# A change to a kernel

A Trainium2 kernel in raw Bass. Each change is traced through the code before it is run; then its result is given, and at the end why.

## The inputs

From the reference program:

~~~python
kernel_name = 'mk_flamingo_gated_d1_seqx_r4_d6f9ee'
~~~

The reference program's inputs, by name, type and shape:

~~~text
x: float32 [16, 100, 512]
ctx_512: float32 [16, 361, 128]
g_xattn: float32 [1]
g_ffn: float32 [1]
L0_xattn_Wq: float32 [512, 512]
L0_xattn_Wkv_expand: float32 [1024, 128]
L0_xattn_Wout: float32 [512, 512]
L0_ffn_router_w: float32 [512, 8]
L0_ffn_gate_w: float32 [8, 512, 1024]
L0_ffn_up_w: float32 [8, 512, 1024]
L0_ffn_down_w: float32 [8, 1024, 512]
~~~

## The kernel

This version passes the check below. Parts that the changes do not touch are left out, as marked.

~~~python
from contextlib import ExitStack
import concourse.bass as bass
from concourse import mybir
F32 = mybir.dt.float32
F32R = mybir.dt.float32r
BF16 = mybir.dt.bfloat16
I32 = mybir.dt.int32
ALU = mybir.AluOpType
ACT = mybir.ActivationFunctionType
AX = mybir.AxisListType
P = 128
BANK = 512
# ... lines 13 to 15 left out
class Signal:
    def __init__(self, sem, per, credit=0):
        self.sem, self.per, self.credit = sem, per, credit
    def after(self, turn, count):
        return turn * self.per + (self.credit + count)
class Chain:
    def __init__(self, eng, sem, per):
        self.eng, self.sem, self.per = eng, sem, per
        self.turn, self.base, self.count = 0, 0, 0
    def begin(self, turn, base):
# ... lines 26 to 35 left out
def flamingo_block(nc, x, ctx, g_xattn, g_ffn, Wq, Wkv, Wout, router_w, gate_w, up_w, down_w, out):
    B, S, H = x.shape
    L = ctx.shape[2]
    E, _, I = gate_w.shape
    HD = 32
    NH = H // HD
    T = B * S
    KC = H // P
    CB = 4
    NCH = B // CB
    CT = CB * S
    HP = P // HD
    NT = CB * KC
# ... lines 49 to 56 left out
    NJ = 4
# ... lines 58 to 65 stand in the diff
    xf = x.rearrange("b s d -> (b s) d")
# ... lines 67 to 70 left out
    x2_rows = nc.dram_tensor("x2_rows", [T, H], F32, kind="Internal").ap()
# ... lines 72 to 74 left out
    with st:
        def sb(name, shape, dt):
            return st.enter_context(nc.sbuf_tensor(name, shape, dt))
        def sem(name):
            return st.enter_context(nc.semaphore(name))
        ident = sb("ident", [P, P], F32)
        eye = sb("eye", [P, P], BF16)
        mask = sb("mask", [P, S], BF16)
        before = sb("before", [P, S], BF16)
        ones = sb("ones", [P, S], BF16)
        rev_e = sb("rev_e", [P, E], F32)
        tanh_x = sb("tanh_x", [P, 1], F32)
# ... lines 87 to 95 left out
        wo_hi = sb("wo_hi", [P, KC, H], F32R)
        wo_lo = sb("wo_lo", [P, KC, H], F32R)
# ... lines 98 to 108 left out
        qT = sb("qT", [P, KC, CT], F32)
        v = sb("v", [P, CB, NH, HD], F32)
# ... lines 111 to 119 stand in the diff
        x1 = sb("x1", [P, CB, XW], F32)
        x2 = sb("x2", [P, CB, H], F32)
# ... lines 122 to 128 left out
        norm1, norm2 = NormBuffers("norm1"), NormBuffers("norm2")
# ... lines 130 to 147 left out
        u_slot = sb("u_slot", [P, 1], I32)
# ... lines 149 to 157 stand in the diff
        idx_now = sb("idx_now", [P, TT], I32)
# ... lines 159 to 167 left out
        h_f = qT[:, 0:2, 0:CAP]
        wq_raw = raw[:, 0, 0:2, :].rearrange("p a b -> p (a b)").rearrange("p (o i) -> p o i", o=KC)
# ... lines 170 to 176 stand in the diff
                self.batches = slice(first, stop)
                self.scale, self.slot_i, self.tok_i = (b[stop - first < CB] for b in (scales, slots, toks))
# ... lines 179 to 186 left out
                self.rank = self.rank_from[first].rearrange("p (i e) -> p i e", e=E)
# ... lines 188 to 196 stand in the diff
        small_loaded = sem("small_loaded")
# ... lines 198 to 201 left out
        w_turned, w_hi_done, w_lo_done = sem("w_turned"), sem("w_hi_done"), sem("w_lo_done")
# ... lines 203 to 209 left out
        x_lo_done = Signal(sem("x_lo_done"), CB)
        cT_ready = Signal(sem("cT_ready"), 1, 1)
        c_hi_done = Signal(sem("c_hi_done"), 1)
# ... lines 213 to 226 stand in the diff
        ao_hi_done = Signal(sem("ao_hi_done"), CB)
        ao_lo_done = Signal(sem("ao_lo_done"), CB)
        y_ready = Signal(sem("y_ready"), CB, 1)
        x1_done = Signal(sem("x1_done"), CB, 2)
        ln2_ready = Signal(sem("ln2_ready"), 1)
        x2_done = Signal(sem("x2_done"), CB)
# ... lines 233 to 238 left out
        hot_done = Signal(sem("hot_done"), 1)
# ... lines 240 to 246 stand in the diff
        wait_passed, pe_wait_passed = sem("wait_passed"), sem("pe_wait_passed")
# ... lines 248 to 270 left out
        CONSTS = 20
# ... lines 272 to 278 stand in the diff
            sp.dma_start(gates[:, 0:1], g_xattn.rearrange("(a b) -> a b", a=1).to_broadcast([P, 1])).then_inc(small_loaded, 16)
            sp.dma_start(gates[:, 1:2], g_ffn.rearrange("(a b) -> a b", a=1).to_broadcast([P, 1])).then_inc(small_loaded, 16)
            sp.dma_start(router[:], router_w.rearrange("(k p) e -> p k e", p=P)).then_inc(small_loaded, 16)
            sp.dma_start(wkv_raw, Wkv.rearrange("(r p) l -> p r l", p=P)).then_inc(wkv_loaded, 16)
            sp.dma_start(wo_raw, Wout.rearrange("(o p) i -> p o i", p=P)).then_inc(wo_loaded, 16)
            def load_chunk(c):
# ... lines 285 to 287 left out
                sp.dma_start(ctx_t[0:S], ctx_chunk[bass.ds(c, 1)].rearrange("c s i d -> (c s) i d")).then_inc(ctx_loaded.sem, 16)
            def load_residual(c, i):
                sp.wait_ge(x1_done.sem, x1_done.after(c, i - 1))
                sp.dma_start(xr[0:S, i % 2, :], xf[bass.ds(c * CT + i * S, S), :]).then_inc(xr_loaded[i % 2].sem, 16)
# ... lines 292 to 301 stand in the diff
                if load_next:
# ... lines 303 to 340 left out
        def _(pool):
# ... lines 342 to 371 left out
                           allow_small_or_imprecise_dtypes=True).then_inc(consts, 1)
# ... lines 373 to 379 stand in the diff
            def normalise(dst, src, ln, i):
                return nc.gpsimd.tensor_scalar(dst[0:S, i, :], src[0:S, i, 0:H], ln.rstd[0:S, i:i + 1],
                                               ln.shift[0:S, i:i + 1], ALU.mult, ALU.add)
            def normalise_tokens(c, i):
                if i == 0:
                    pool.wait_ge(ln1_ready.sem, ln1_ready.after(c, 1))
                    pool.sem_inc(wait_passed, 1)
                normalise(xn, xt, norm1, i).then_inc(xn_done.sem, 1)
# ... lines 388 to 394 stand in the diff
                pool.wait_ge(slots_done.sem, slots_done.after(c, part.number + 1))
                pool.sem_inc(wait_passed, 1)
# ... lines 397 to 402 left out
            def attend(c, first, last):
# ... lines 404 to 406 left out
                for n in range(NT):
# ... lines 408 to 414 stand in the diff
# ... lines 415 to 420 left out
            for i in range(CB):
# ... lines 422 to 429 stand in the diff
            with pool.Fori(0, NCH - 2) as c:
                attend(c + 1, False, False)
            attend(NCH - 1, False, True)
            pool.wait_ge(tok_scattered.sem, tok_scattered.after(NCH - 1, 0))
# ... lines 434 to 462 left out
            def wait_sent(u):
                pool.wait_ge(rows_sent.sem, rows_sent.after(u, 16 * TT))
                pool.sem_inc(unit_sent.sem, 1)
# ... lines 466 to 472 stand in the diff
# ... lines 473 to 499 left out
        def _(act):
            def copy(dst, src):
                return nc.scalar.activation(dst, src, ACT.Copy)
            for s in (exp_done, silu_done, h_hi_done):
                act.sem_inc(s.sem, s.credit)
            def split_weights(n):
# ... lines 506 to 512 stand in the diff
            def split_context(c, bank=misc_b):
                act.wait_ge(cT_ready.sem, cT_ready.after(c, 1))
# ... lines 515 to 525 stand in the diff
            def keep_values(c, i):
                act.wait_ge(v_ready.sem, v_ready.after(c, i + 1))
                copy(v[0:S, i].rearrange("p h d -> p (h d)"), turn_b[i % 2][0:S, :]).then_inc(v_done.sem, 1)
# ... lines 529 to 535 stand in the diff
                     bank[:, 0:KC * S].rearrange("p (k s) -> p k s", k=KC)).then_inc(x2T_copied.sem, 1)
# ... lines 537 to 572 stand in the diff
# ... lines 573 to 582 left out
            for i in range(CB):
                split_token(0, i, first_token_b[i])
# ... lines 585 to 596 stand in the diff
            attend(NCH - 1, False, True)
# ... lines 598 to 642 left out
        def _(dve):
# ... lines 644 to 646 left out
            def lo_part(dst, src, hi):
                return nc.vector.tensor_tensor(dst, src, hi.bitcast(F32), ALU.subtract)
            def norm_step(ln, part, b=slice(0, CB)):
# ... lines 650 to 675 left out
            NORM_STEPS = 16
            for s in (pT_copied, x1_done, rank_used, h_done, h_lo_done, g_lo_done, rows_done, *w_lo):
                dve.sem_inc(s.sem, s.credit)
            def split_weights(n):
# ... lines 680 to 683 left out
                lo_part(lo, weight_b[n][:], hi).then_inc(w_lo_done, 1)
            def stats(c, i):
                if i == 0:
# ... lines 687 to 693 stand in the diff
            def split_context(c, bank=misc_b):
                dve.wait_ge(c_hi_done.sem, c_hi_done.after(c, 1))
                lo_part(c_lo[:], bank[:, 0:CT], c_hi[:]).then_inc(c_lo_done.sem, 1)
# ... lines 697 to 710 stand in the diff
                hi, lo = (gu_hi[:, s, w], gu_lo[:, s, w]) if w < 2 else (dn_hi[:, s], dn_lo[:, s])
                lo_part(lo, raw[:, s, w, :].rearrange("p (k n) -> p k n", k=KC if w < 2 else JC), hi).then_inc(w_lo[w].sem, 1)
            def choose(c, part, k):
# ... lines 714 to 743 left out
            CHOOSE_STEPS = 10
            def place(c, part, k):
# ... lines 746 to 759 left out
                else:
                    dve.sem_inc(rank_used.sem, 1)
            PLACE_STEPS = 6
# ... lines 763 to 777 stand in the diff
# ... lines 778 to 780 left out
                    dve.sem_inc(ln1_ready.sem, 1)
# ... lines 782 to 834 stand in the diff
                elif not first:
# ... lines 836 to 854 left out
            with dve.Fori(0, NCH - 2) as c:
                chain.begin(c + 1, done)
                attend(c + 1, False, False)
# ... lines 858 to 864 stand in the diff
                    choose(NCH - 1, part0, k - 7)
                norm_step(norm2, k, part1.batches)
            dve.wait_ge(x2_done.sem, x2_done.after(NCH - 1, CB // 2))
# ... lines 868 to 960 left out
        def _(pe):
            def three(dst, a, b, first, last):
                nc.tensor.matmul(dst, a[0], b[0], start=first, stop=False)
                nc.tensor.matmul(dst, a[0], b[1], start=False, stop=False)
                return nc.tensor.matmul(dst, a[1], b[0], start=False, stop=last)
# ... lines 966 to 968 left out
            def turn_weights(n):
# ... lines 970 to 974 left out
                elif n == 9:
                    pe.wait_ge(x_lo_done.sem, x_lo_done.after(0, 1))
                for o in range(4):
                    src = (wq_raw[:, o, n * P:(n + 1) * P] if n < 4 else wkv_raw[:, (n - 4) * 4 + o, :] if n < 6 else
# ... lines 979 to 1011 stand in the diff
                    ins = three(bank, (wkv_hi[:, r], wkv_lo[:, r]), (c_hi[:], c_lo[:]), True, True)
                else:
                    pe.wait_ge(x_lo_done.sem, x_lo_done.after(c, CB))
                    for k in range(KC):
                        ins = three(bank, (wq_hi[:, k, r], wq_lo[:, k, r]), (x_hi[:, k, :], x_lo[:, k, :]), k == 0, k == KC - 1)
                ins.then_inc(kq_ready.sem, 1)
            def values(c, i):
                if i < 2:
                    pe.wait_ge(pT_copied.sem, pT_copied.after(c, 0))
                else:
                    pe.wait_ge(v_done.sem, v_done.after(c, i - 1))
# ... lines 1023 to 1038 stand in the diff
                    pe.wait_ge(v_done.sem, v_done.after(c, CB - 1 + n))
                else:
                    pe.wait_ge(pT_copied.sem, pT_copied.after(c, n - 1))
                for h in range(HP):
                    ins = nc.tensor.transpose(turn_b[n % 2][0:S, h * S:(h + 1) * S], pn[0:S, n % DEEP, h, :], ident[0:S, 0:S])
# ... lines 1044 to 1060 stand in the diff
                pe.wait_ge(x2_done.sem, x2_done.after(c, i + 1))
                if bank is misc_b:
                    if i:
                        pe.wait_ge(x2T_copied.sem, x2T_copied.after(c, i))
                    elif last:
                        pe.wait_ge(rank_used.sem, rank_used.after(c, 0))
                    else:
                        pe.wait_ge(c_lo_done.sem, c_lo_done.after(c + 2, 1))
                for k in range(KC):
                    ins = nc.tensor.transpose(bank[:, k * S:(k + 1) * S], x2[0:S, i, k * P:(k + 1) * P], ident[0:S, 0:S])
                ins.then_inc(x2T_ready.sem, 1)
            def route(c):
                pe.wait_ge(x2T_copied.sem, x2T_copied.after(c, CB))
                for k in range(KC):
                    for i in range(CB):
                        ins = nc.tensor.matmul(whole.logits[i * HD:(i + 1) * HD, :], router_wide[:, k, :],
                                               x2T[:, k, i * S:(i + 1) * S], start=k == 0, stop=k == KC - 1,
                                               tile_position=(0, i * HD), skip_group_check=True)
# ... lines 1079 to 1086 left out
            def turn_logits(c):
                pe.wait_ge(ex_t_done.sem, ex_t_done.after(c, 1))
                pe.sem_inc(pe_wait_passed, 1)
                nc.tensor.transpose(whole.turned, ex_t[:], ident[:]).then_inc(ex_ready.sem, 1)
            def rank(c, part):
                pe.wait_ge(hot_done.sem, hot_done.after(c, part.number + 1))
                nc.tensor.matmul(part.rank_from[part.first], before[0:S, :], hot[0:S, part.batches].rearrange("p i e -> p (i e)"),
                                 start=True, stop=False, skip_group_check=True)
                for i in range(part.first, part.stop - 1):
                    nc.tensor.matmul(part.rank_from[i + 1], ones[0:S, :],
                                     hot[0:S, i:i + 1, :].to_broadcast([S, part.stop - 1 - i, E]), start=False, stop=False,
                                     skip_group_check=True)
                for i in range(part.first, part.stop):
                    ins = nc.tensor.matmul(part.total, ones[0:S, :], hot[0:S, i, :], start=False,
                                           stop=i == part.stop - 1, skip_group_check=True)
                ins.then_inc(rank_ready.sem, 1)
            def find(part):
                pe.wait_ge(in_unit_done, part.number + 1)
                for i in range(part.first, part.stop):
                    for t in range(TT):
                        ins = nc.tensor.matmul(found_b[0:TR, t:t + 1], in_unit[0:S, i, t, :], tok_less[0:S, i:i + 1],
                                               start=i == 0 and t == 0, stop=i == CB - 1, skip_group_check=True)
# ... lines 1109 to 1151 stand in the diff
            for i in range(CB):
# ... lines 1153 to 1155 left out
            for t in range(2 * KC):
                keys_or_queries(0, t)
# ... lines 1158 to 1165 stand in the diff
            attend(NCH - 1, False, True)
            pe.wait_ge(rank_used.sem, rank_used.after(NCH - 1, 0))
# ... lines 1168 to 1251 left out
~~~

## The check

Each version is built for the chip and then run in the instruction-level simulator with its race detector on. The run must end, and the outputs must be finite and agree with the reference within bounds. A version can fail by a data race, a semaphore race, a deadlock, NaN or inf, wrong values, a read of memory that it has not written, or a refusal by the build. The simulator fills memory that was never written with NaN and refuses most reads of bytes that still belong to an earlier tile.

## Change 1, to the kernel above

~~~diff
--- before.py
+++ after.py
@@ -58,8 +58,6 @@
     JW = I // NJ
     JC = JW // P
     DEEP = 3
-    SOONER = 2
-    SPARE_FROM = 14
     KEEP = HP + 2
     XW = H + 8
     assert L == P and H == KC * P and CB * S <= BANK and JW * KC == JC * H == 1024
@@ -111,9 +109,9 @@
         pr = sb("pr", [P, 2, HP, S], F32)
         pn = sb("pn", [P, DEEP, HP, S], F32)
         pT = sb("pT", [P, KEEP, HP, S], F32)
-        nmx = sb("nmx", [P, DEEP, HP], F32)
-        tot = sb("tot", [P, DEEP, HP], F32)
-        inv = sb("inv", [P, DEEP, HP], F32)
+        nmx = sb("nmx", [P, HP, KC], F32)
+        tot = sb("tot", [P, HP, KC], F32)
+        inv = sb("inv", [P, HP, KC], F32)
         ao_hi = sb("ao_hi", [P, KC, S], F32R)
         ao_lo = sb("ao_lo", [P, KC, S], F32R)
         xr = sb("xr", [P, 2, H], F32)
@@ -149,9 +147,9 @@
         u_count = sb("u_count", [P, 1], F32)
         more_units = sb("more_units", [P, 1], I32)
         units = sb("units", [1, 2 * UNITS_MAX], I32)
-        staging = sb("staging", [P, max(2 * 3 * 1024, KC * CB * HP * S)], F32)
-        raw = staging[:, 0:2 * 3 * 1024].rearrange("p (s w n) -> p s w n", s=2, w=3)
-        keys_b = staging[:, 0:KC * CB * HP * S].rearrange("p (m i j s) -> p m i j s", m=KC, i=CB, j=HP)
+        staging = sb("staging", [P, 2 * 3 * 1024], F32)
+        raw = staging[:].rearrange("p (s w n) -> p s w n", s=2, w=3)
+        kT = staging[:, 2 * 3 * 1024 - KC * CT:].rearrange("p (m t) -> p m t", m=KC)
         gu_hi = sb("gu_hi", [P, 2, 2, KC, JW], F32R)
         gu_lo = sb("gu_lo", [P, 2, 2, KC, JW], F32R)
         idx_next = sb("idx_next", [P, TT], I32)
@@ -170,7 +168,7 @@
         wo_raw = x2[:]
         wkv_raw = raw[:, 0, 2, :].rearrange("p (r l) -> p r l", l=L)
         banks = [st.enter_context(nc.psum_tensor(f"bank{i}", [P, BANK], F32)) for i in range(8)]
-        score_b, turn_b, out_b, misc_b = banks[0:3], banks[3:5], banks[5:7], banks[7]
+        score_b, turn_b, out_b, misc_b = banks[0:4], banks[4:6], banks[6], banks[7]
         class Part:
             def __init__(self, number, first, stop, bank):
                 self.number, self.first, self.stop, self.count = number, first, stop, stop - first
@@ -188,9 +186,8 @@
         whole = Part(0, 0, CB, misc_b)
         last_parts = Part(0, 0, CB // 2, misc_b), Part(1, CB // 2, CB, turn_b[1])
         weight_b = banks[0:6] + banks[4:8]
-        first_token_b, first_context_b = (banks[7], banks[0], banks[2], banks[3]), banks[6]
-        token_b = misc_b, out_b[1], misc_b, out_b[1]
-        last_row_b, found_b = banks[0:4], out_b[0]
+        first_token_b, first_context_b = (banks[7], *banks[1:4]), banks[6]
+        last_row_b, found_b = banks[0:4], turn_b[0]
         in_unit = pT[:].rearrange("p a j s -> p (a j s)")[:, 0:CB * CAP].rearrange("p (i t q) -> p i t q", i=CB, t=TT)
         gate_b, up_b, y_b, xT_b = banks[0:2], banks[2:4], banks[4:6], banks[6:8]
         wq_loaded, wo_loaded, wkv_loaded = sem("wq_loaded"), sem("wo_loaded"), sem("wkv_loaded")
@@ -213,14 +210,13 @@
         c_lo_done = Signal(sem("c_lo_done"), 1)
         kq_ready = Signal(sem("kq_ready"), 2 * KC)
         kq_done = Signal(sem("kq_done"), 2 * KC)
-        keys_zeroed = sem("keys_zeroed")
         v_ready = Signal(sem("v_ready"), CB)
         v_done = Signal(sem("v_done"), CB)
-        s_ready = Signal(sem("s_ready"), NT)
+        s_ready = Signal(sem("s_ready"), CB)
         max_done = Signal(sem("max_done"), NT)
-        exp_done = Signal(sem("exp_done"), NT, DEEP)
+        exp_done = Signal(sem("exp_done"), NT, HP)
         inv_done = Signal(sem("inv_done"), NT)
-        probs = Signal(sem("probs"), NT, DEEP)
+        probs = Signal(sem("probs"), NT, HP)
         pT_ready = Signal(sem("pT_ready"), NT, DEEP)
         pT_copied = Signal(sem("pT_copied"), NT, NT)
         o_ready = Signal(sem("o_ready"), CB, 1)
@@ -240,7 +236,8 @@
         rank_ready = Signal(sem("rank_ready"), 1)
         rank_used = Signal(sem("rank_used"), 1, 2)
         slots_done = Signal(sem("slots_done"), 1)
-        rows_stored = Signal(sem("rows_stored"), 32, 16)
+        x1_stored = Signal(sem("x1_stored"), 16, 16)
+        x2_stored = Signal(sem("x2_stored"), 16, 16)
         tok_scattered = Signal(sem("tok_scattered"), 16 * (CB + 1), 16 * 3)
         dve_chain = sem("dve_chain")
         rows_known = sem("rows_known")
@@ -272,7 +269,8 @@
         block = st.enter_context(nc.Block())
         @block.sync
         def _(sp):
-            sp.sem_inc(rows_stored.sem, rows_stored.credit)
+            sp.sem_inc(x1_stored.sem, x1_stored.credit)
+            sp.sem_inc(x2_stored.sem, x2_stored.credit)
             sp.dma_start(xt[0:S], x_chunk[0]).then_inc(xt_loaded.sem, 16)
             sp.dma_start(ctx_t[0:S], ctx_chunk[0]).then_inc(ctx_loaded.sem, 16)
             sp.dma_start(wq_raw, Wq.rearrange("(o p) i -> p o i", p=P)).then_inc(wq_loaded, 16)
@@ -292,10 +290,10 @@
             def store_x1(c):
                 sp.wait_ge(x1_done.sem, x1_done.after(c, CB))
                 sp.dma_start(x1_rows[bass.ds(c * CT, CT), 0:H].rearrange("(i s) d -> s i d", s=S), x1[0:S, :, 0:H]
-                             ).then_inc(rows_stored.sem, 16)
+                             ).then_inc(x1_stored.sem, 16)
             def store_x2(c):
                 sp.wait_ge(x2_done.sem, x2_done.after(c, CB))
-                sp.dma_start(x2_rows[bass.ds(c * CT, CT), :].rearrange("(i s) d -> s i d", s=S), x2[0:S]).then_inc(rows_stored.sem, 16)
+                sp.dma_start(x2_rows[bass.ds(c * CT, CT), :].rearrange("(i s) d -> s i d", s=S), x2[0:S]).then_inc(x2_stored.sem, 16)
             def rows_of_chunk(c, load_next):
                 for i in range(2, CB):
                     load_residual(c, i)
@@ -373,7 +371,6 @@
             nc.gpsimd.iota(first_rows[:, 0:1], [[0, 1]], base=0, channel_multiplier=1).then_inc(consts, 1)
             nc.gpsimd.iota(first_rows[:, 1:2], [[0, 1]], base=0, channel_multiplier=SLOTS).then_inc(consts, 1)
             pool.wait_ge(consts, CONSTS)
-            nc.gpsimd.memset(staging[:, 3 * 1024:], 0.0).then_inc(keys_zeroed, 1)
             nc.gpsimd.dma_start(token_table.rearrange("(p n) o -> p (n o)", p=P), empty[:]).then_inc(tok_scattered.sem, 16)
             nc.gpsimd.dma_start(unit_table[0:E, :], first_rows[:]).then_inc(tok_scattered.sem, 16)
             nc.gpsimd.dma_start(unit_table[E:UNITS_MAX, :], first_rows[0:UNITS_MAX - E, :]).then_inc(tok_scattered.sem, 16)
@@ -388,7 +385,7 @@
             def normalise_rows(c, i):
                 if i == 0:
                     pool.wait_ge(ln2_ready.sem, ln2_ready.after(c, 1))
-                    pool.wait_ge(rows_stored.sem, rows_stored.after(c, 0))
+                    pool.wait_ge(x2_stored.sem, x2_stored.after(c, 0))
                     pool.sem_inc(wait_passed, 1)
                 normalise(x2, x1, norm2, i).then_inc(x2_done.sem, 1)
             def scatter_tokens(c, part):
@@ -408,7 +405,7 @@
                     pool.wait_ge(inv_done.sem, inv_done.after(c, n + 1))
                     pool.wait_ge(pT_ready.sem, pT_ready.after(c, n + 1 - DEEP))
                     nc.gpsimd.tensor_tensor(pn[0:S, n % DEEP], pr[0:S, n % 2],
-                                            inv[0:S, n % DEEP].unsqueeze(2).to_broadcast([S, HP, S]),
+                                            inv[0:S, n % HP].unsqueeze(2).to_broadcast([S, HP, S]),
                                             ALU.mult).then_inc(probs.sem, 1)
                     if 4 <= n < 4 + CB and not first:
                         normalise_rows(c - 1, n - 4)
@@ -422,8 +419,6 @@
                 normalise_tokens(0, i)
             pool.wait_ge(small_loaded, 48)
             nc.gpsimd.tensor_copy(router_wide[:, :, 0:E], router[:]).then_inc(router_widened, 1)
-            pool.wait_ge(w_turned, 6)
-            nc.gpsimd.memset(staging[:, 0:3 * 1024], 0.0).then_inc(keys_zeroed, 1)
             nc.gpsimd.memset(x1[:], 0.0).then_inc(x1_cleared, 1)
             pool.wait_ge(tok_scattered.sem, tok_scattered.after(0, 0))
             attend(0, True, False)
@@ -466,7 +461,8 @@
             def first_slot(u):
                 return pool.value_load(units[0:1, bass.ds(u * 2 + 1, 1)], min_val=0, max_val=slot_max)
             slot_max = E * SLOTS - CAP
-            pool.wait_ge(rows_stored.sem, rows_stored.after(NCH, 0))
+            pool.wait_ge(x1_stored.sem, x1_stored.after(NCH, 0))
+            pool.wait_ge(x2_stored.sem, x2_stored.after(NCH, 0))
             pool.wait_ge(first_known, 1)
             pool.sem_inc(wait_passed, 1)
             gather_tokens(0)
@@ -506,7 +502,7 @@
                 act.wait_ge(w_turned, n + 1)
                 dst = wq_hi[:, n, :] if n < KC else wkv_hi[:, (n - 4) * 512:(n - 3) * 512] if n < 6 else wo_hi[:, n - 6, :]
                 copy(dst, weight_b[n][:]).then_inc(w_hi_done, 1)
-            def split_token(c, i, bank):
+            def split_token(c, i, bank=misc_b):
                 act.wait_ge(xT_ready.sem, xT_ready.after(c, i + 1))
                 copy(x_hi[:, :, i * S:(i + 1) * S],
                      bank[:, 0:KC * S].rearrange("p (k s) -> p k s", k=KC)).then_inc(x_hi_done.sem, 1)
@@ -515,11 +511,9 @@
                 copy(c_hi[:], bank[:, 0:CT]).then_inc(c_hi_done.sem, 1)
             def keep(c, t):
                 act.wait_ge(kq_ready.sem, kq_ready.after(c, t + 1))
-                m, bank = t // 2, score_b[(NT + t) % DEEP]
+                m, bank = t // 2, score_b[t % HP]
                 if t % 2 == 0:
-                    for j in range(HP):
-                        r = slice(j * HD, (j + 1) * HD)
-                        ins = copy(keys_b[r, m, :, j, :], bank[r, 0:CT].rearrange("p (i s) -> p i s", i=CB))
+                    ins = copy(kT[:, m, :], bank[:, 0:CT])
                 else:
                     ins = nc.scalar.activation(qT[:, m, :], bank[:, 0:CT], ACT.Copy, scale=SCALE)
                 ins.then_inc(kq_done.sem, 1)
@@ -529,7 +523,7 @@
             def split_output(c, i):
                 act.wait_ge(o_ready.sem, o_ready.after(c, i + 1))
                 act.wait_ge(y_ready.sem, y_ready.after(c, i))
-                copy(ao_hi[:], out_b[i % 2][:, 0:KC * S].rearrange("p (k s) -> p k s", k=KC)).then_inc(ao_hi_done.sem, 1)
+                copy(ao_hi[:], out_b[:, 0:KC * S].rearrange("p (k s) -> p k s", k=KC)).then_inc(ao_hi_done.sem, 1)
             def keep_normed(c, i, bank=misc_b):
                 act.wait_ge(x2T_ready.sem, x2T_ready.after(c, i + 1))
                 copy(x2T[:, :, i * S:(i + 1) * S],
@@ -537,36 +531,38 @@
             def exp_logits(c):
                 act.wait_ge(logits_ready.sem, logits_ready.after(c, 1))
                 nc.scalar.activation(ex_t[:], whole.logits, ACT.Exp, scale=-1.0).then_inc(ex_t_done.sem, 1)
+            def exponentials(c, n):
+                act.wait_ge(max_done.sem, max_done.after(c, n + 1))
+                act.wait_ge(probs.sem, probs.after(c, n - 2 + 1))
+                for h in range(KC):
+                    ins = nc.scalar.activation(pr[0:S, n % 2, h, :], score_b[n % HP][0:S, h * S:(h + 1) * S], ACT.Exp,
+                                               bias=nmx[0:S, n % HP, h:h + 1],
+                                               accum_out=tot[0:S, n % HP, h:h + 1])
+                ins.then_inc(exp_done.sem, 1)
             def attend(c, first, last):
-                sooner = SOONER if last else 0
-                for n in range(NT + 1):
-                    if n < NT:
-                        act.wait_ge(max_done.sem, max_done.after(c, n + 1))
-                        act.wait_ge(probs.sem, probs.after(c, n - 2 + 1))
-                        for h in range(HP):
-                            ins = nc.scalar.activation(pr[0:S, n % 2, h, :], score_b[n % DEEP][0:S, h * S:(h + 1) * S], ACT.Exp,
-                                                       bias=nmx[0:S, n % DEEP, h:h + 1],
-                                                       accum_out=tot[0:S, n % DEEP, h:h + 1])
-                        ins.then_inc(exp_done.sem, 1)
-                    if n < CB - 1:
-                        keep_values(c, n + 1)
-                    if n >= 8 and n % HP == 0:
-                        split_output(c, n // HP - 2)
-                    if 2 <= n < 2 + CB and not last:
-                        split_token(c + 1, n - 2, token_b[n - 2])
-                    if n == 2 + CB and not last:
+                for n in range(NT):
+                    i, r = n // HP, n % HP
+                    exponentials(c, n)
+                    if n == 0:
+                        keep_values(c, CB - 1)
+                    if n in (1, 2, 4, 6) and not last:
+                        split_token(c + 1, n // 2 if n != 1 else 0)
+                    if n == 8 and not last:
                         split_context(c + 1)
-                    if 8 - sooner <= n < 8 - sooner + CB and not first:
-                        keep_normed(c - 1, n - 8 + sooner)
-                    if n == 14 - sooner and not first:
+                    if 9 <= n < 9 + CB and not first:
+                        keep_normed(c - 1, n - 9)
+                    if r == 0 and i:
+                        split_output(c, i - 1)
+                    if n == 13 and not first:
                         exp_logits(c - 1)
                 for t in range(2 * KC):
+                    if not last:
+                        keep(c + 1, t)
                     if t == KC:
                         split_output(c, CB - 1)
-                    if not last:
-                        keep(c + 1, t)
                 if not last:
-                    keep_values(c + 1, 0)
+                    for i in range(CB - 1):
+                        keep_values(c + 1, i)
             def split(u, j, w):
                 s = j % 2
                 act.wait_ge(raw_loaded[w][s].sem, raw_loaded[w][s].after(u, 16 * (j // 2 + 1)))
@@ -585,12 +581,12 @@
             act.wait_ge(small_loaded, 48)
             nc.scalar.activation(tanh_x[:], gates[:, 0:1], ACT.Tanh).then_inc(tanh_done, 1)
             nc.scalar.activation(tanh_f[:], gates[:, 1:2], ACT.Tanh).then_inc(tanh_done, 1)
-            act.wait_ge(keys_zeroed, 2)
             for t in range(2 * KC):
                 keep(0, t)
                 if t % 2 == 1:
                     split_weights(6 + t // 2)
-            keep_values(0, 0)
+            for i in range(CB - 1):
+                keep_values(0, i)
             attend(0, True, False)
             with act.Fori(0, NCH - 2) as c:
                 attend(c + 1, False, False)
@@ -687,7 +683,7 @@
                     dve.wait_ge(xt_loaded.sem, xt_loaded.after(c, 16))
                     dve.wait_ge(xn_done.sem, xn_done.after(c, 0))
                 link(nc.vector.bn_stats(norm1.bn[0:S, i, :], xt[0:S, i, :]))
-            def split_token(c, i, bank):
+            def split_token(c, i, bank=misc_b):
                 dve.wait_ge(x_hi_done.sem, x_hi_done.after(c, i + 1))
                 lo_part(x_lo[:, :, i * S:(i + 1) * S], bank[:, 0:KC * S].rearrange("p (k s) -> p k s", k=KC),
                         x_hi[:, :, i * S:(i + 1) * S]).then_inc(x_lo_done.sem, 1)
@@ -697,14 +693,16 @@
             def residual(c, i):
                 dve.wait_ge(y_ready.sem, y_ready.after(c, i + 1))
                 dve.wait_ge(xr_loaded[i % 2].sem, xr_loaded[i % 2].after(c, 16 * (i // 2 + 1)))
-                dve.wait_ge(rows_stored.sem, rows_stored.after(c, 0))
-                nc.vector.scalar_tensor_tensor(out=x1[0:S, i, 0:H], in0=out_b[i % 2][0:S, :], scalar=tanh_x[0:S, 0:1],
+                dve.wait_ge(x1_stored.sem, x1_stored.after(c, 0))
+                if i == 0:
+                    dve.wait_ge(x2_done.sem, x2_done.after(c, 0))
+                nc.vector.scalar_tensor_tensor(out=x1[0:S, i, 0:H], in0=out_b[0:S, :], scalar=tanh_x[0:S, 0:1],
                                                in1=xr[0:S, i % 2, :], op0=ALU.mult, op1=ALU.add).then_inc(x1_done.sem, 1)
                 dve.wait_ge(x1_done.sem, x1_done.after(c, i + 1))
                 link(nc.vector.bn_stats(norm2.bn[0:S, i, :], x1[0:S, i, 0:H]))
             def low_output(c, i):
                 dve.wait_ge(ao_hi_done.sem, ao_hi_done.after(c, i + 1))
-                lo_part(ao_lo[:], out_b[i % 2][:, 0:KC * S].rearrange("p (k s) -> p k s", k=KC), ao_hi[:]).then_inc(ao_lo_done.sem, 1)
+                lo_part(ao_lo[:], out_b[:, 0:KC * S].rearrange("p (k s) -> p k s", k=KC), ao_hi[:]).then_inc(ao_lo_done.sem, 1)
             def split(u, j, w):
                 s = j % 2
                 dve.wait_ge(w_hi[w].sem, w_hi[w].after(u, j + 1))
@@ -763,15 +761,30 @@
             def settled(step, c, part, k):
                 chain.settle()
                 step(c, part, k)
-            def spare(c, k):
-                if k < CHOOSE_STEPS:
-                    settled(choose, c, whole, k)
-            NORM_SPLIT = 4
             def first_rows_norm(c, begin, end):
                 for part in range(begin, end):
                     if part % 2 == 1 and part // 2 < PLACE_STEPS:
                         place(c - 1, whole, part // 2)
                     norm_step(norm2, part, last_parts[0].batches)
+            def row_max(c, n):
+                if n % HP == 0:
+                    dve.wait_ge(s_ready.sem, s_ready.after(c, n // HP + 1))
+                nc.vector.tensor_reduce(nmx[0:S, n % HP], score_b[n % HP][0:S, 0:KC * S].rearrange("p (h s) -> p h s", h=KC),
+                                        AX.X, ALU.max, negate=True).then_inc(max_done.sem, 1)
+            def inverse(c, n):
+                dve.wait_ge(exp_done.sem, exp_done.after(c, n + 1))
+                dve.wait_ge(probs.sem, probs.after(c, n + 1 - HP))
+                nc.vector.reciprocal(inv[0:S, n % HP], tot[0:S, n % HP]).then_inc(inv_done.sem, 1)
+            def keep_turned(c, n):
+                dve.wait_ge(pT_ready.sem, pT_ready.after(c, n + 1))
+                dve.wait_ge(o_ready.sem, o_ready.after(c, (n - KEEP) // HP + 1 if n >= KEEP else 0))
+                nc.vector.tensor_copy(pT[0:S, n % KEEP], turn_b[n % 2][0:S, 0:KC * S].rearrange("p (h s) -> p h s", h=KC)
+                                      ).then_inc(pT_copied.sem, 1)
+            def rows_norm(c, begin, end):
+                for part in range(begin, end):
+                    norm_step(norm2, part)
+                if end == NORM_STEPS:
+                    dve.sem_inc(ln2_ready.sem, 1)
             def attend(c, first, last):
                 if not last:
                     for i in range(CB):
@@ -782,53 +795,59 @@
                 if first:
                     for n in range(6, 10):
                         split_weights(n)
-                if not first:
-                    residual(c - 1, CB - 1)
-                for n in range(NT + 4):
-                    if 2 <= n < NT + 2:
-                        m = n - 2
-                        dve.wait_ge(exp_done.sem, exp_done.after(c, m + 1))
-                        dve.wait_ge(probs.sem, probs.after(c, m + 1 - DEEP))
-                        nc.vector.reciprocal(inv[0:S, m % DEEP], tot[0:S, m % DEEP]).then_inc(inv_done.sem, 1)
-                    if last and n >= SPARE_FROM:
-                        spare(c - 1, 3 * (n - SPARE_FROM))
-                    if n < NT:
-                        b = n % DEEP
-                        dve.wait_ge(s_ready.sem, s_ready.after(c, n + 1))
-                        dve.wait_ge(exp_done.sem, exp_done.after(c, n + 1 - DEEP))
-                        nc.vector.tensor_reduce(nmx[0:S, b], score_b[b][0:S, 0:HP * S].rearrange("p (h s) -> p h s", h=HP),
-                                                AX.X, ALU.max, negate=True).then_inc(max_done.sem, 1)
-                    if last and n >= SPARE_FROM:
-                        spare(c - 1, 3 * (n - SPARE_FROM) + 1)
-                    if 3 <= n < NT + 3:
-                        m = n - 3
-                        dve.wait_ge(pT_ready.sem, pT_ready.after(c, m + 1))
-                        dve.wait_ge(o_ready.sem, o_ready.after(c, (m - KEEP) // HP + 1 if m >= KEEP else 0))
-                        nc.vector.tensor_copy(pT[0:S, m % KEEP], turn_b[m % 2][0:S, 0:HP * S].rearrange("p (h s) -> p h s", h=HP)
-                                              ).then_inc(pT_copied.sem, 1)
-                    if last and n >= SPARE_FROM:
-                        spare(c - 1, 3 * (n - SPARE_FROM) + 2)
-                    if n in (9, 13, 17):
-                        low_output(c, n // HP - 2)
-                    if n == 19 and last:
-                        first_rows_norm(c, 0, NORM_SPLIT)
-                    if n in (12, 17, 19):
-                        residual(c, (n - 11) // HP)
-                    if n < 4 and not first:
-                        for part in range(n * 4, n * 4 + 4):
-                            norm_step(norm2, part)
-                        if n == 3:
-                            dve.sem_inc(ln2_ready.sem, 1)
-                    if 4 <= n < 4 + CB and not last:
-                        split_token(c + 1, n - 4, token_b[n - 4])
-                    if n == 4 + CB and not last:
+                for i in range(CB):
+                    n = HP * i
+                    row_max(c, n)
+                    if i:
+                        keep_turned(c, n - 1)
+                    row_max(c, n + 1)
+                    if i == 1 and not first:
+                        rows_norm(c - 1, 12, NORM_STEPS)
+                    row_max(c, n + 2)
+                    inverse(c, n)
+                    row_max(c, n + 3)
+                    if i == 0 and not first:
+                        residual(c - 1, CB - 1)
+                    if i == 1 and not last:
+                        split_token(c + 1, 2)
+                    if i == 2 and not last:
                         split_context(c + 1)
-                    if n == 17 and not first and not last:
-                        for k in range(CHOOSE_STEPS):
+                    if i:
+                        low_output(c, i - 1)
+                    inverse(c, n + 1)
+                    keep_turned(c, n)
+                    if i == 0 and not first:
+                        rows_norm(c - 1, 0, 4)
+                    if i == 0 and not last:
+                        split_token(c + 1, 0)
+                    inverse(c, n + 2)
+                    keep_turned(c, n + 1)
+                    if i == 0 and not first:
+                        rows_norm(c - 1, 4, 8)
+                    if i < 2 and not last:
+                        split_token(c + 1, 1 + 2 * i)
+                    inverse(c, n + 3)
+                    if i == CB - 1 and last:
+                        residual(c, i - 1)
+                        for k in range(5):
                             settled(choose, c - 1, whole, k)
+                    keep_turned(c, n + 2)
+                    if i == 0 and not first:
+                        rows_norm(c - 1, 8, 12)
+                    if i and not (i == CB - 1 and last):
+                        residual(c, i - 1)
+                if last:
+                    for k in range(5, CHOOSE_STEPS):
+                        settled(choose, c - 1, whole, k)
+                keep_turned(c, NT - 1)
+                if not first and not last:
+                    for k in range(CHOOSE_STEPS):
+                        settled(choose, c - 1, whole, k)
+                if last:
+                    first_rows_norm(c, 0, 4)
                 low_output(c, CB - 1)
                 if last:
-                    first_rows_norm(c, NORM_SPLIT, NORM_STEPS)
+                    first_rows_norm(c, 4, NORM_STEPS)
                     dve.sem_inc(ln2_ready.sem, 1)
                     split(0, 0, 0)
                     residual(c, CB - 1)
@@ -858,7 +877,7 @@
                 assert chain.count == PER_CHUNK, chain.count
             chain.begin(NCH - 1, done)
             attend(NCH - 1, False, True)
-            dve.wait_ge(rows_stored.sem, rows_stored.after(NCH - 1, 0))
+            dve.wait_ge(x2_stored.sem, x2_stored.after(NCH - 1, 0))
             part0, part1 = last_parts
             for k in range(NORM_STEPS):
                 if 7 <= k < 15:
@@ -979,33 +998,31 @@
                            wo_raw[:, o, (n - 6) * P:(n - 5) * P])
                     ins = nc.tensor.transpose(weight_b[n][:, o * P:(o + 1) * P], src, ident[:])
                 ins.then_inc(w_turned, 1)
-            def turn_chunk(c, i, bank, first):
+            def turn_chunk(c, i, bank=misc_b, first=False):
                 pe.wait_ge(xn_done.sem, xn_done.after(c, i + 1))
                 if first:
                     if i:
-                        pe.wait_ge(w_lo_done, i if i == 1 else i + 1)
+                        pe.wait_ge(w_lo_done, i + 1)
                 elif i == 0:
                     pe.wait_ge(rank_used.sem, rank_used.after(c - 2, 0))
-                elif i == 1:
-                    pe.wait_ge(x1_done.sem, x1_done.after(c - 1, 0))
                 else:
-                    pe.wait_ge(x_lo_done.sem, x_lo_done.after(c, i - 1))
+                    pe.wait_ge(x_lo_done.sem, x_lo_done.after(c, i))
                 for k in range(KC):
                     ins = nc.tensor.transpose(bank[:, k * S:(k + 1) * S], xn[0:S, i, k * P:(k + 1) * P], ident[0:S, 0:S])
                 ins.then_inc(xT_ready.sem, 1)
             def turn_context(c, bank=misc_b):
                 pe.wait_ge(ctx_loaded.sem, ctx_loaded.after(c, 16))
                 if bank is misc_b:
-                    pe.wait_ge(x_lo_done.sem, x_lo_done.after(c, CB - 1))
+                    pe.wait_ge(x_lo_done.sem, x_lo_done.after(c, CB))
                 for i in range(CB):
                     ins = nc.tensor.transpose(bank[:, i * S:(i + 1) * S], ctx_t[0:S, i, :], ident[0:S, 0:S])
                 ins.then_inc(cT_ready.sem, 1)
             def keys_or_queries(c, t):
-                m, bank = t // 2, score_b[(NT + t) % DEEP][:, 0:CT]
-                if t < DEEP:
-                    pe.wait_ge(exp_done.sem, exp_done.after(c - 1, NT + t - DEEP + 1))
+                m, bank = t // 2, score_b[t % HP][:, 0:CT]
+                if t < HP:
+                    pe.wait_ge(exp_done.sem, exp_done.after(c - 1, NT + t - HP + 1))
                 else:
-                    pe.wait_ge(kq_done.sem, kq_done.after(c, t - DEEP + 1))
+                    pe.wait_ge(kq_done.sem, kq_done.after(c, t - HP + 1))
                 r = slice(m * P, (m + 1) * P)
                 if t % 2 == 0:
                     pe.wait_ge(c_lo_done.sem, c_lo_done.after(c, 1))
@@ -1023,16 +1040,22 @@
                 r = slice(i * S, (i + 1) * S)
                 three(turn_b[i % 2][0:S, :], (c_hi[:, r], c_lo[:, r]), (wkv_hi[:, H:2 * H], wkv_lo[:, H:2 * H]),
                       True, True).then_inc(v_ready.sem, 1)
-            def scores(c, n):
-                i, m, b = n // KC, n % KC, n % DEEP
+            def mask_scores(c, n):
+                i, r = n // HP, n % HP
                 if n == 0:
                     pe.wait_ge(kq_done.sem, kq_done.after(c, 2 * KC))
-                if n >= DEEP:
-                    pe.wait_ge(exp_done.sem, exp_done.after(c, n - DEEP + 1))
-                nc.tensor.matmul(score_b[b][0:S, 0:HP * S], eye[0:S, 0:S], mask[0:S].unsqueeze(1).to_broadcast([S, HP, S]),
-                                 start=True, stop=False)
-                nc.tensor.matmul(score_b[b][0:S, 0:HP * S], qT[:, m, i * S:(i + 1) * S],
-                                 keys_b[:, m, i].rearrange("p j s -> p (j s)"), start=False, stop=True).then_inc(s_ready.sem, 1)
+                elif i:
+                    pe.wait_ge(exp_done.sem, exp_done.after(c, n - HP + 1))
+                nc.tensor.matmul(score_b[r][0:S, 0:KC * S], eye[0:S, 0:S], mask[0:S].unsqueeze(1).to_broadcast([S, KC, S]),
+                                 start=True, stop=False, skip_group_check=True)
+            def scores(c, i):
+                t = slice(i * S, (i + 1) * S)
+                for m in range(KC):
+                    for r in range(HP):
+                        p = slice(r * HD, (r + 1) * HD)
+                        ins = nc.tensor.matmul(score_b[r][0:S, m * S:(m + 1) * S], qT[p, m, t], kT[p, m, t], start=False,
+                                               stop=m == KC - 1, tile_position=(r * HD, 0), skip_group_check=True)
+                ins.then_inc(s_ready.sem, 1)
             def turn_probs(c, n):
                 pe.wait_ge(probs.sem, probs.after(c, n + 1))
                 if n < 2:
@@ -1044,17 +1067,17 @@
                 ins.then_inc(pT_ready.sem, 1)
             def weigh(c, i):
                 pe.wait_ge(pT_copied.sem, pT_copied.after(c, HP * (i + 1)))
-                pe.wait_ge(x1_done.sem, x1_done.after(c, i - 1))
+                pe.wait_ge(x1_done.sem, x1_done.after(c, i))
                 for m in range(KC):
                     for j in range(HP):
-                        ins = nc.tensor.matmul(out_b[i % 2][j * HD:(j + 1) * HD, m * S:(m + 1) * S], v[0:S, i, m * HP + j, :],
-                                               pT[0:S, (i * KC + m) % KEEP, j, :], start=True, stop=True,
+                        ins = nc.tensor.matmul(out_b[j * HD:(j + 1) * HD, m * S:(m + 1) * S], v[0:S, i, m * HP + j, :],
+                                               pT[0:S, (i * HP + j) % KEEP, m, :], start=True, stop=True,
                                                tile_position=(0, j * HD))
                 ins.then_inc(o_ready.sem, 1)
             def project(c, i):
                 pe.wait_ge(ao_lo_done.sem, ao_lo_done.after(c, i + 1))
                 for k in range(KC):
-                    ins = three(out_b[i % 2][0:S, :], (ao_hi[:, k, :], ao_lo[:, k, :]), (wo_hi[:, k, :], wo_lo[:, k, :]),
+                    ins = three(out_b[0:S, :], (ao_hi[:, k, :], ao_lo[:, k, :]), (wo_hi[:, k, :], wo_lo[:, k, :]),
                                 k == 0, k == KC - 1)
                 ins.then_inc(y_ready.sem, 1)
             def turn_normed(c, i, last, bank=misc_b):
@@ -1109,43 +1132,78 @@
                 if part.stop == CB:
                     ins.then_inc(found, 1)
             def attend(c, first, last):
-                sooner = SOONER if last else 0
-                for n in range(DEEP):
-                    scores(c, n)
-                    if n:
-                        values(c, n)
-                for n in range(NT + 4):
-                    if n + DEEP < NT:
-                        scores(c, n + DEEP)
-                    if n == 0:
-                        values(c, CB - 1)
-                    if n == 1 and first:
-                        pe.wait_ge(w_lo_done, 10)
-                    if 1 <= n < 1 + CB and not last:
-                        turn_chunk(c + 1, n - 1, token_b[n - 1], False)
-                    if n == 1 + CB and not last:
+                for n in range(HP):
+                    mask_scores(c, n)
+                scores(c, 0)
+                if not first:
+                    project(c - 1, CB - 1)
+                values(c, CB - 1)
+                if first:
+                    pe.wait_ge(w_lo_done, 10)
+                if not last:
+                    turn_chunk(c + 1, 0)
+                for i in range(CB):
+                    n = HP * i
+                    if i:
+                        turn_probs(c, n - 1)
+                    if i == 1 and not last:
+                        turn_chunk(c + 1, 2)
+                    if i == 2 and not last:
                         turn_context(c + 1)
-                    if 7 - sooner <= n < 7 - sooner + CB and not first:
-                        turn_normed(c - 1, n - 7 + sooner, last)
-                    if n < NT:
-                        turn_probs(c, n)
-                    if n == 9 and not last:
+                    if i == CB - 1 and not first:
+                        turn_normed(c - 1, 3, last)
+                    if i:
+                        weigh(c, i - 1)
+                    if i == CB - 1 and not last:
                         pe.wait_ge(x_lo_done.sem, x_lo_done.after(c + 1, CB))
-                    if n >= 5 and n % HP == 1:
-                        weigh(c, n // HP - 1)
-                    if n in (8, 12, 16, 18 if last else 19):
-                        project(c, n // HP - 2 if n < NT + 2 else CB - 1)
-                    if n == 11 - sooner and not first:
+                        keys_or_queries(c + 1, 0)
+                    turn_probs(c, n)
+                    if i < CB - 1:
+                        mask_scores(c, n + 4)
+                    if i == 0 and not last:
+                        turn_chunk(c + 1, 1)
+                    if i == 2 and not first:
+                        turn_normed(c - 1, 0, last)
+                    if i:
+                        project(c, i - 1)
+                    if i == 2 and not first:
+                        turn_normed(c - 1, 1, last)
+                    if i == CB - 1 and not first:
                         route(c - 1)
-                    if n == 13 - sooner and not first:
-                        turn_logits(c - 1)
-                    if n == 17 - sooner and not first:
-                        rank(c - 1, whole)
-                    if n >= 13 and not last:
-                        for t in range(n - 13, n - 12) if n < NT + 3 else range(6, 2 * KC):
-                            keys_or_queries(c + 1, t)
+                    if i == CB - 1 and not last:
+                        keys_or_queries(c + 1, 1)
+                    turn_probs(c, n + 1)
+                    if i == 1 and not last:
+                        turn_chunk(c + 1, 3)
+                    if i < CB - 1:
+                        mask_scores(c, n + 5)
+                    else:
+                        if not last:
+                            keys_or_queries(c + 1, 2)
+                        if not first:
+                            turn_logits(c - 1)
+                    turn_probs(c, n + 2)
+                    if i == 2 and not first:
+                        turn_normed(c - 1, 2, last)
+                    if i < CB - 1:
+                        mask_scores(c, n + 6)
+                        mask_scores(c, n + 7)
+                        scores(c, i + 1)
                 if not last:
-                    values(c + 1, 0)
+                    keys_or_queries(c + 1, 3)
+                turn_probs(c, NT - 1)
+                if not last:
+                    keys_or_queries(c + 1, 4)
+                if not first:
+                    rank(c - 1, whole)
+                weigh(c, CB - 1)
+                if not last:
+                    for t in range(5, 2 * KC):
+                        keys_or_queries(c + 1, t)
+                    for i in range(CB - 1):
+                        values(c + 1, i)
+                else:
+                    project(c, CB - 1)
             for n in range(6):
                 turn_weights(n)
             turn_context(0, first_context_b)
@@ -1158,8 +1216,9 @@
                 if t == 0:
                     for n in range(6, 10):
                         turn_weights(n)
-            values(0, 0)
-            pe.wait_ge(w_lo_done, 7)
+            for i in range(CB - 1):
+                pe.wait_ge(w_lo_done, 7 + i % 2)
+                values(0, i)
             attend(0, True, False)
             with pe.Fori(0, NCH - 2) as c:
                 attend(c + 1, False, False)
~~~

### Trace

1. Hunks in order.
 - SOONER and SPARE_FROM are dropped. nmx, tot and inv become [P,HP,KC].
 - staging becomes 6144 columns. keys_b becomes kT over the last KC*CT columns.
 - score_b = banks 0-3, turn_b = 4-5, out_b = 6, misc_b = 7. first_token_b is banks 7,1,2,3. found_b is bank 4.
 - keys_zeroed goes. s_ready counts CB per chunk. exp_done and probs carry credit HP. rows_stored splits into x1_stored and x2_stored.
 - SP, Pool, ACT, DVE and PE orders are rewritten. Scores become row-tiled matmuls, and turn/weigh index by (i,r).

2. Head mapping. Slot n = 4i+r holds row group r, and column block m is `qT[p, m, t]` with p = 32r..32r+31. The head is therefore m*4+r. weigh reads `v[0:S, i, m * HP + j, :]` with `pT[0:S, (i * HP + j) % KEEP, m, :]`, the same head. HP = H/NH grouping = 4 and KC = 4 (turn_weights uses n<4 for wq), so pr, pn and pT of [.,HP,S] fit h in range(KC).

3. Are the row-tiled writes legal? Row tile r writes only bank r, and the Trainium skill's page on PSUM forbids different row tiles in one bank at the same time. The four concurrent tiles use four banks. Each bank first gets the mask matmul with start=True, which sets the bits of all 4S columns. The four start=False products then add. Both operands start at partition 32r, matching tile_position. One residual point: the mask runs from rows 0..S-1 and tile r=3 later writes that bank. The skill's TensorE page says matmuls start and complete in program order, yet the PSUM page warns about row tiles, so a small doubt remains.

4. Does the kT area collide? KC*CT ≤ 2048, so kT starts at 4096 or later. wq_raw is columns 0-2047 and wkv_raw 2048-3071, so they are disjoint. kT has no zero blocks, so keys_zeroed is not needed: keep writes all 128 partitions and CT columns. Expert loads into raw[:,1,2] at the end are in left-out SP lines. The old keys_b began at column 0, so the first raw load had to be guarded already. That guard itself is not printed.

5. Score banks. mask_scores(c,4) waits exp_done 1, and (c,7) waits exp_done 4. scores(c,1) follows, then s_ready. row_max(c,4) waits s_ready 2, which lies behind exp 0..3, so rewriting nmx[0..3] is ordered. keys_or_queries(c+1,0) waits `NT + t - HP + 1` = 13, i.e. exp 12, the last reader of bank 0; t=3 waits 16. For t=4, kq_done 1 frees bank 0. mask_scores(c,0) waits all 8 kq_done. At c=0,t=0 the value is -16+4+13 = 1, met by the credit 4.

6. tot and inv. exp n waits probs n-1, so the inverse of n-4 is past. `probs.after(c, n + 1 - HP)` covers the reader of inv slot n-4.

7. pT with KEEP = 6. n=6 waits o_ready 1, and weigh(c,0) stands before turn_probs(4). n=10 waits 2, and n=14 waits 3, with weigh(c,2) before turn_probs(12). All are reachable.

8. One out_b. weigh(c,i) waits x1_done(c,i), i.e. residual i-1. project waits ao_lo_done. ACT rewrites ao_hi after y_ready(c,i). For i=0, residual(c-1,3) runs in DVE round i=0 and its project follows scores(c,0) on PE. The order closes.

9. misc_b. turn_chunk tokens 0-3 sit after PE scores(0), probs 0, probs 3 and probs 5. ACT copies them at n=1,2,4,6 and DVE subtracts at i=0,0,1,1. Chunk 1 waits x_lo_done 1, whose DVE step follows keep_turned(0), already fed by turn_probs(0). turn_context waits x_lo_done 4. turn_normed 0 waits c_lo_done(c+1), done by DVE at i=2 before low_output(c,1); ACT does its half at n=8 before split_output(c,1). turn_normed 1,2,3 wait the copies at ACT n=9,10,11. No cycle.

10. Round i=3 could deadlock, as it is crowded. PE: probs 11, turn_normed 3, weigh 2, keys 0 (exp 12), probs 12, project 2, route, keys 1 (exp 13), probs 13, keys 2 (exp 14), turn_logits, probs 14, keys 3 (exp 15), probs 15. ACT exp 13 needs probs 12 (Pool n=11). exp_logits needs route, which has passed. exp 14 needs Pool 12, which needs pT_ready 10. exp 15 needs Pool 13, hence inverse 13, which follows low_output(c,2), fed by weigh 2 and ACT n=12. It moves.

11. The last chunk has choose 0-4 before keep_turned(14). choose needs turn_logits, which stands before turn_probs(14). turn_probs(15) needs only pT_copied 14. rank waits hot_done from choose, with keep_turned(15) and weigh(3) later. No wait points back.

12. x1/x2 reuse. The old shared wait is now two. residual waits x1_stored(c,0), and at i=0 also `x2_done.after(c, 0)`, so Pool has finished reading x1 of chunk c-1. Pool does those rows at n=4..7, and n=7 needs inverse 7, which DVE issues before residual(c,0). Pool's x2 writes wait x2_stored(c,0). The final wait is 16+16*NCH on each, matching one store each per chunk. Splitting gives each in-flight DMA stream its own semaphore.

13. Startup. turn_chunk(0,i) into bank i waits w_lo_done i+1, and weight i sat in bank i. values(0,i) waits 7 or 8, and weights 6 and 7 sat in banks 4 and 5. values(0,2) waits v_done 1+1, and ACT now keeps 0,1,2 before attend. Bank 6 (weight 8) and bank 7 (weight 9) are covered by w_lo_done 10, before the first turn_chunk(1,0) and weigh.

14. values(c+1,0) and (c+1,1) wait all 16 pT_copied. Token 2 waits v_done(2-1)=1, bank 4's reader. values(c,3) waits v_done 3, above the 2 that bank 5 needs. turn_probs 0 and 1 wait v_done 3 and 4.

15. Tail banks. found_b = bank 4, whose last reader keep_turned(14) is behind weigh(3). Part 1 uses bank 5, free after keep_turned(15). y_b = banks 4-5 covered both roles before too.

16. DVE chain count. Four bn_stats of norm2, norm2 steps 0-4, 4-8, 8-12, 12-16, and 10 choose steps equal the old totals. norm2 step 15 precedes residual(c,0), which rewrites bn.

17. Weighing. No fault follows from the printed lines. The riskiest new access is the four row tiles adding into mask-seeded banks; one bank per row tile keeps the four tiles apart, and step 3's small doubt about the mask remains. Next are the hidden SP guard on raw and any hidden s_ready count. The forecast is that it passes.

Verdict before the run: it passes the check (chance of passing: 80 in 100).

### Result

The version passed the check. It also gave the right result on a Trainium2 chip.

## Why change 1 passed

A near version deadlocked:

~~~text
DeadlockException: Deadlock detected!
simulate(): machine quiescent with 14 timeline(s) still parked — deadlock:
  Core 0: ACT waits for PE, PE waits for DVE, DVE waits for ACT.
  The program has branches, so an instruction said to be still to come may never run.
  Core 0: ACT is stuck at I-965 (Activation, kernel.py:498): xT_ready (Sem117) is 7 and must be >= 8. PE I-3331 (Matmult, kernel.py:1009) would add 1, but comes 3 instructions after I-3328, where PE is stuck; 4 more instructions would add to it.
[cut]
~~~

From that version to this one (the hunks that bear on the fault; 3 others are left out):

~~~diff
--- before.py
+++ after.py
@@ -546,12 +546,12 @@
                     if n == 0:
                         keep_values(c, CB - 1)
+                    if n in (1, 2, 4, 6) and not last:
+                        split_token(c + 1, n // 2 if n != 1 else 0)
+                    if n == 8 and not last:
+                        split_context(c + 1)
+                    if 9 <= n < 9 + CB and not first:
+                        keep_normed(c - 1, n - 9)
                     if r == 0 and i:
                         split_output(c, i - 1)
-                    if 1 <= n < 1 + CB and not last:
-                        split_token(c + 1, n - 1)
-                    if n == 8 and not last:
-                        split_context(c + 1)
-                    if 8 <= n < 8 + CB and not first:
-                        keep_normed(c - 1, n - 8)
                     if n == 13 and not first:
                         exp_logits(c - 1)
@@ -809,4 +809,8 @@
                     if i == 0 and not first:
                         residual(c - 1, CB - 1)
+                    if i == 1 and not last:
+                        split_token(c + 1, 2)
+                    if i == 2 and not last:
+                        split_context(c + 1)
                     if i:
                         low_output(c, i - 1)
@@ -815,8 +819,6 @@
                     if i == 0 and not first:
                         rows_norm(c - 1, 0, 4)
-                    if i < 2 and not last:
-                        split_token(c + 1, 2 * i)
-                    if i == 2 and not last:
-                        split_context(c + 1)
+                    if i == 0 and not last:
+                        split_token(c + 1, 0)
                     inverse(c, n + 2)
                     keep_turned(c, n + 1)
@@ -1149,12 +1151,8 @@
                     if i == 2 and not last:
                         turn_context(c + 1)
-                    if i == 2 and not first:
-                        turn_normed(c - 1, 0, last)
+                    if i == CB - 1 and not first:
+                        turn_normed(c - 1, 3, last)
                     if i:
                         weigh(c, i - 1)
-                    if i == 1 and not last:
-                        turn_chunk(c + 1, 3)
-                    if i == 2 and not first:
-                        turn_normed(c - 1, 1, last)
                     if i == CB - 1 and not last:
                         pe.wait_ge(x_lo_done.sem, x_lo_done.after(c + 1, CB))
@@ -1174,6 +1174,6 @@
                         keys_or_queries(c + 1, 1)
                     turn_probs(c, n + 1)
-                    if i == 2 and not first:
-                        turn_normed(c - 1, 3, last)
+                    if i == 1 and not last:
+                        turn_chunk(c + 1, 3)
                     if i < CB - 1:
                         mask_scores(c, n + 5)
~~~

The tightest place is the loop of ordered queues that splits tokens 2 and 3 of the next chunk. With `i` = 3, `turn_chunk` waits `x_lo_done.after(c, i)`, so DVE must have finished token 2.

In the near version PE had `turn_chunk(c + 1, 3)` before `turn_probs(c, 4)`. ACT took token 3 at n = 4, ahead of exponentials 5. DVE took token 2 only after `inverse(c, n + 1)`, that is inverse 5, which waits for exponentials 5.

The message fits chunk 1: xT_ready is 7 of 8, PE stands three instructions before the increment (the first of four transposes), and ACT waits for PE, PE for DVE, DVE for ACT. The DVE line is not named; inverse 5 is likely.

In the passing version DVE runs `split_token(c + 1, 2)` before `low_output` and inverse 5. It needs only the ACT copy at n = 4, fed by `turn_chunk(c + 1, 2)`, which stands ahead of `weigh(c, 0)`. PE turns token 3 after `turn_probs(c, 5)`, and ACT copies it at n = 6. Each wait then points to something earlier in another queue.

The deciding rule is in the code and message: waits combined with each queue's order must form no cycle. Each of these moves run alone: not run.

The trace in hindsight. The forecast was right. Step 9 placed the token splits correctly but wrote "No cycle" without following token 3, so the decisive wait was not closed.

False: step 1, "SP, Pool, ACT, DVE and PE orders are rewritten" (in the printed hunks SP changes only its semaphores, and Pool drops two memsets and changes waits and an index); step 2, "HP = H/NH grouping" (`HP = P // HD` = 4); step 11, "needs only pT_copied 14" (also probs 16); step 13, "turn_chunk(0,i) into bank i waits w_lo_done i+1" (token 0 uses bank 7 without that wait) and "waits v_done 1+1" (it is 1); step 14, "waits v_done 3" (it is 2, just enough for bank 5).

Steps 4, 11 and 16 leaned on left-out lines. The chip's right result speaks for step 3's mask and row-tile order in that run only.

To carry over. When work is interleaved on several in-order queues, follow every hand-off between them, including the last token: list what stands ahead of each producer on its own queue and check that none of it waits on the consumer.
